# A change to a kernel

A Trainium2 kernel in raw Bass. Each change is traced through the code before it is run; then its result is given, and at the end why.

## The inputs

The reference program's inputs, by name, type and shape:

~~~text
x: float32 [8, 224, 1024]
ctx_2048: float32 [8, 750, 1024]
mask_BxS2_bk0: bool [8, 750]
L0_ffn_ln1_w: float32 [1024]
L0_ffn_ln2_w: float32 [1024]
L0_ffn_Wq: float32 [1024, 1024]
L0_ffn_Wk: float32 [1024, 1024]
L0_ffn_Wv: float32 [1024, 1024]
L0_ffn_Wo: float32 [1024, 1024]
L0_ffn_A: float32 [1024, 16]
L0_ffn_B: float32 [16, 4096]
L0_ffn_W_in_base: float32 [4096, 1024]
L0_ffn_W_up_base: float32 [4096, 1024]
L0_ffn_W_down: float32 [1024, 4096]
~~~

## The kernel

This version passes the check below. Parts that the changes do not touch are left out, as marked.

~~~python
from contextlib import ExitStack
import concourse.bass as bass
from concourse import mybir
from concourse.alu_op_type import AluOpType as ALU
F32 = mybir.dt.float32
F32R = mybir.dt.float32r
U8 = mybir.dt.uint8
ACT = mybir.ActivationFunctionType
AX = mybir.AxisListType
B, S, D, M = 8, 224, 1024, 750
FF, R, H, HD = 4096, 16, 16, 64
P = 128
T = B * S
TS = 112
NT = T // TS
DC = D // P
MC, MS = 6, M // 6
MH = -(-M // 4) * 2
MP = 2 * MH
HP = H // 2
NB = 4
BT = NT // NB
BW = T // NB
VW = H * R + R
# ... lines 25 to 31 left out
PASSES = ((0, 0), (0, 1), (1, 0))
def wait(eng, sem, n):
    if isinstance(n, int) and n <= 0:
        return
    eng.wait_ge(sem, n)
def wait_alone(eng, sem, n, passed):
    wait(eng, sem, n)
    if not isinstance(n, int):
        eng.sem_inc(passed, 1)
# ... lines 41 to 49 left out
def fold(nc, dram, keep, first):
    ctx = ExitStack()
    with ctx:
        sb = lambda n, s, d=F32: ctx.enter_context(nc.sbuf_tensor(n, s, d))
        pb = lambda n, s: ctx.enter_context(nc.psum_tensor(n, s, F32))
        sem = lambda n: ctx.enter_context(nc.semaphore(n))
# ... lines 56 to 58 left out
        GP = 4
# ... lines 60 to 107 left out
        def _(pool):
            nc.gpsimd.memset(keep["ident"][:], 0.0).then_inc(ident_zero, 1)
# ... lines 110 to 119 left out
            for h in range(BQ):
                pool.wait_ge(b_hi_ready, 3 * h + 3)
                nc.gpsimd.tensor_tensor(b_stack[32:32 + R, :], b_raw[32:32 + R, :], b_hi[32:32 + R, :].bitcast(F32),
                                        ALU.subtract).then_inc(b_split, 3)
# ... lines 124 to 128 left out
        def _(pe):
            pe.wait_ge(a_in, 16)
            for co in range(DC):
                if co % LC == 0:
                    pe.wait_ge(wo_in[co // LC], 16)
                for h in range(2):
                    last = nc.tensor.matmul(ps_woaT[0:R, h, :], a_sb[:, co, :], wo[:, co, h * 512:(h + 1) * 512],
                                            start=(co == 0), stop=(co == DC - 1))
            last.then_inc(woaT_done, 1)
            pe.wait_ge(woaT_ready, 1)
            pe.wait_ge(ident_ready, 1)
            for ci in range(DC):
                last = nc.tensor.transpose(ps_woa[:, ci, :], woaT[:, ci * P:(ci + 1) * P], keep["ident"][0:R, 0:R])
            last.then_inc(woa_done, 1)
            pe.wait_ge(woa_ready, 2)
            for hp in range(HP):
# ... lines 145 to 147 left out
                for h in range(2):
                    last = nc.tensor.matmul(ps_wvT[hp // GP * 2 + h][g * 2 * R:(g + 1) * 2 * R, :], woa[:, hp, :],
                                            wv[:, hp, h * 512:(h + 1) * 512], start=True, stop=True)
                if g == GP - 1:
                    last.then_inc(wvT_done, 1)
            for g in range(HP // GP):
                pe.wait_ge(wvT_ready, 2 * g + 2)
                for q in range(2):
                    wait(pe, wv_evac, 4 * (2 * g + q))
                    for c in range(4 * q, 4 * q + 4):
                        last = nc.tensor.transpose(ps_wv[:, c % 4 * P:(c % 4 + 1) * P], wvT[:, g, c * P:(c + 1) * P], keep["ident"][:])
                    last.then_inc(wv_done, 1)
        @block.scalar
        def _(act):
            def split_b(h):
# ... lines 163 to 165 left out
                for at, out in ((0, b_stack[0:R, :]), (32, b_hi[32:32 + R, :]), (64, b_stack[64:64 + R, :])):
                    nc.scalar.activation(out, b_raw[at:at + R, :], ACT.Copy).then_inc(b_hi_ready, 1)
# ... lines 168 to 171 left out
            for c in range(DC):
                nc.scalar.activation(wvx[:, c, H * R:VW], a_sb[:, c, :], ACT.Copy,
                                     scale=keep["ln2"][:, c:c + 1]).then_inc(wvx_full, 1)
            act.wait_ge(woaT_done, 1)
            nc.scalar.activation(woaT[:], ps_woaT[0:R].rearrange("p a n -> p (a n)"), ACT.Copy).then_inc(woaT_ready, 1)
            act.wait_ge(woa_zero, 1)
            act.wait_ge(woa_done, 1)
            nc.scalar.activation(woa[0:HD, :, 0:R], ps_woa[0:HD, :, :], ACT.Copy).then_inc(woa_ready, 1)
            nc.scalar.activation(woa[HD:P, :, R:2 * R], ps_woa[HD:P, :, :], ACT.Copy).then_inc(woa_ready, 1)
            split_b(2)
            for g in range(HP // GP):
                act.wait_ge(wvT_done, g + 1)
                for h in range(2):
                    nc.scalar.activation(wvT[:, g, h * 512:(h + 1) * 512], ps_wvT[2 * g + h][:], ACT.Copy).then_inc(wvT_ready, 1)
# ... lines 186 to 202 left out
class Context:
# ... lines 204 to 210 left out
    def load(self, sp, b=0, passed=None, chunks=range(DC)):
        for c in chunks:
            wait_alone(sp, self.lo, b * DC + (c - self.RING + 1), passed)
            sp.dma_start(self.raw[:, c % self.RING, :],
                         self.dram["ctxT"][bass.ds(b, 1), c].rearrange("o p m -> p (o m)")).then_inc(self.loaded[c % self.RING], 16)
    def split_high(self, act, b=0, chunks=range(DC)):
        for c in chunks:
            wait(act, self.loaded[c % self.RING], (b * (DC // self.RING) + (c // self.RING + 1)) * 16)
            wait(act, self.used, b * (2 * DC) + (c + 1 - DC))
            self.nc.scalar.activation(self.parts[:, c, 0, 0:M], self.raw[:, c % self.RING, :], ACT.Copy).then_inc(self.hi, 1)
# ... lines 221 to 225 left out
def cross(nc, dram, keep, first, weights):
    ctx = ExitStack()
    with ctx:
        sb = lambda n, s, d=F32: ctx.enter_context(nc.sbuf_tensor(n, s, d))
        pb = lambda n, s: ctx.enter_context(nc.psum_tensor(n, s, F32))
        sem = lambda n: ctx.enter_context(nc.semaphore(n))
# ... lines 232 to 239 left out
        prob = sb("prob", [TS, 2, MP])
# ... lines 241 to 246 left out
        vout = sb("vout", [TS, H, 2, R], F32R)
        low = sb("low", [TS, 2])
        total = sb("total", [TS, 2])
        rinv = sb("rinv", [TS, 1])
# ... lines 251 to 259 left out
        ps_s = pb("ps_s", [P, 2, 512])
        ps_r = pb("ps_r", [P, 2, 512])
        ps_t = [pb("ps_t0", [P, 2, 512]), pb("ps_t1", [P, 2, 512])]
# ... lines 263 to 274 left out
        passed = {n: sem("passed_" + n) for n in ("sp", "pool", "dve")}
        block = ctx.enter_context(nc.Block())
        def schedule(eng, step):
            def run(b, j, steady):
                def at(k):
                    return Tile(b, j + k) if steady or 0 <= 2 * b + j + k < NT else None
                at.step = Tile(b, j)
                step(at)
# ... lines 283 to 287 left out
            for t in range(NT - 2, NT + 2):
                run(t // 2, t % 2, False)
        @block.sync
        def _(sp):
            def load_cx(b):
                for m in range(MC):
                    wait_alone(sp, cx_lo, b * MC + (m - CXR + 1), passed["sp"])
                    sp.dma_start(ctx_raw[:, m % CXR, :], dram["ctx"][bass.ds(b, 1), m].rearrange("o p d -> p (o d)")).then_inc(cx_in[m % CXR], 16)
            def load_xa(t):
                wait_alone(sp, xn_ready, t.count() - 2, passed["sp"])
                sp.dma_start(xa[:, t.par, :], dram["x"][bass.ds(t.index * TS, TS), :]).then_inc(xa_in[t.par], 16)
            def load_xb(t):
                wait(sp, resid_ready, t.count() - 2)
                wait_alone(sp, z_ready, t.count() - 2, passed["sp"])
                sp.dma_start(xb[:, t.par, :], dram["x"][bass.ds(t.index * TS, TS), :]).then_inc(xb_in[t.par], 16)
            def load_mask(b):
                wait_alone(sp, bias_ready, b, passed["sp"])
                sp.dma_start(mask8[:], dram["mask"][bass.ds(b, 1), :].to_broadcast([TS, M])).then_inc(mask_in, 16)
            def batch(b, last):
                if not last:
# ... lines 308 to 310 left out
                if not last:
                    load_mask(b + 1)
                    load_xa(Tile(b, 3))
                    first.load(sp, b + 1, passed["sp"])
                load_xb(Tile(b, 1))
            load_mask(0)
            first.load(sp, chunks=range(first.RING, DC))
            batch(0, False)
# ... lines 319 to 325 stand in the diff
            nc.gpsimd.memset(bias[:, M:MP], -MASKED / CROSS_SCALE).then_inc(bias_pad, 1)
            def step(at):
                t, tm2 = at(1), at(-2)
                if t is not None and t.par == 0:
                    wait(pool, mask_in, (t.batch + 1) * 16)
                    wait(pool, bias_pad, 1)
                    wait_alone(pool, low_ready, t.batch * 2, passed["pool"])
                    nc.gpsimd.tensor_scalar(bias[:, 0:M], mask8[:], MASKED / CROSS_SCALE, -MASKED / CROSS_SCALE,
                                            ALU.mult, ALU.add).then_inc(bias_ready, 1)
                if t is None and tm2 is not None and at(-1) is None:
                    weights.scale(pool, 0, "ln1")
                if tm2 is not None:
                    wait(pool, resid_ready, tm2.count())
                    pool.dma_start(dram["resid"][bass.ds(tm2.index * TS, TS), :], resid[:]).then_inc(resid_out, 16)
                    wait(pool, zT_lo, tm2.count())
                    pool.dma_start(dram["zT"][:, bass.ds(tm2.index, 1)].rearrange("p o h c t -> p (o h) c t"),
                                   zT[:].bitcast(F32)).then_inc(zT_out, 16)
                    wait(pool, v_lo, tm2.count())
                    pool.dma_start(dram["v"][:, :, bass.ds(tm2.index, 1)].rearrange("q p o n -> p q (o n)"),
                                   vout[:].bitcast(F32).rearrange("p (q g) e r -> p q (g e r)", g=2)).then_inc(v_out, 16)
            schedule(pool, step)
            pool.wait_ge(resid_out, 16 * NT)
            pool.wait_ge(zT_out, 16 * NT)
            pool.wait_ge(v_out, 16 * NT)
        @block.tensor
        def _(pe):
            def step(at):
                t, t1, tm1, tm2 = at(0), at(1), at(-1), at(-2)
                def prob_transposed():
                    wait(pe, exp_done, tm1.count())
                    wait(pe, zT_lo, tm1.count() - 2)
                    for m in range(MC):
                        last = nc.tensor.transpose(ps_t[0][0:MS, m // 3, (m % 3) * TS:(m % 3 + 1) * TS],
                                                   prob[:, tm1.par, m * MS:(m + 1) * MS], keep["ident"][0:TS, 0:TS])
                    last.then_inc(pT_done, 1)
                if t is not None:
# ... lines 362 to 364 left out
                    for c in range(DC):
                        if t.par == 0:
                            wait(pe, ctT_lo, t.batch * DC + (c + 1))
                        for m in range(2):
                            for i, (u, v) in enumerate(PASSES):
                                last = nc.tensor.matmul(ps_s[0:TS, m, 0:MH], xnT[:, u, c, :], ctT[:, c, v, m * MH:(m + 1) * MH],
                                                        start=(c == 0 and i == 0), stop=(c == DC - 1 and i == 2))
                        last.then_inc(ctT_used, 1)
# ... lines 373 to 376 left out
                if t1 is not None:
# ... lines 378 to 380 left out
                    for c in range(DC):
                        last = nc.tensor.transpose(ps_t[1][:, c // 4, (c % 4) * TS:(c % 4 + 1) * TS],
                                                   xn[:, c * P:(c + 1) * P], keep["ident"][0:TS, 0:TS])
                    last.then_inc(xT_done, 1)
                if tm2 is not None:
                    wait(pe, z_ready, tm2.count())
                    wait(pe, pT_lo, tm2.count() + 1 if tm1 is not None else NT)
                    for c in range(DC):
                        last = nc.tensor.transpose(ps_t[0][:, c // 4, (c % 4) * TS:(c % 4 + 1) * TS],
                                                   z[:, c * P:(c + 1) * P], keep["ident"][0:TS, 0:TS])
                    last.then_inc(zT_done, 1)
                if tm1 is not None:
                    wait(pe, pT_lo, tm1.count())
                    wait(pe, x1_ready, tm1.count() - 1)
                    for m in range(MC):
                        if tm1.par == 0:
                            wait(pe, cx_lo, tm1.batch * MC + (m + 1))
                        for h in range(2):
                            for i, (u, v) in enumerate(PASSES):
                                last = nc.tensor.matmul(ps_r[0:TS, h, :], pT[:, u, m, :], cx[:, m, v, h * 512:(h + 1) * 512],
                                                        start=(m == 0 and i == 0), stop=(m == MC - 1 and i == 2))
                        last.then_inc(cx_used, 1)
                if tm2 is not None:
                    wait(pe, zT_lo, tm2.count())
                    wait(pe, xnT_lo, tm2.count() + 3 if t1 is not None else NT)
                    for c in range(DC):
                        for i, (u, v) in enumerate(PASSES):
                            last = nc.tensor.matmul(ps_t[1][0:TS, 0, 0:VW], zT[:, u, c, :], keep["wvx"][:, v, c, :],
                                                    start=(c == 0 and i == 0), stop=(c == DC - 1 and i == 2))
                    last.then_inc(v_done, 1)
            schedule(pe, step)
# ... lines 412 to 414 left out
        def _(act):
            def cx_high(b, ms):
                for m in ms:
                    wait(act, cx_in[m % CXR], (b * (MC // CXR) + (m // CXR + 1)) * 16)
                    wait(act, cx_used, b * (2 * MC) + (m + 1 - MC))
                    nc.scalar.activation(cx[:, m, 0, :], ctx_raw[:, m % CXR, :], ACT.Copy).then_inc(cx_hi, 1)
            def step(at):
# ... lines 422 to 428 left out
                if tm1 is not None:
                    wait(act, pT_done, tm1.count())
                    wait(act, cx_used, (tm1.count() - 1) * MC)
                    nc.scalar.activation(pT[:, 0].rearrange("p (a b) t -> p a (b t)", a=2),
                                         ps_t[0][0:MS, :, 0:3 * TS], ACT.Copy).then_inc(pT_hi, 1)
                if t1 is not None:
                    wait(act, xT_done, t1.count())
                    wait(act, ctT_used, (t1.count() - 1) * DC)
                    nc.scalar.activation(W4(xnT, 0), T4(ps_t[1]), ACT.Copy).then_inc(xnT_hi, 1)
# ... lines 438 to 441 left out
                if tm2 is not None:
# ... lines 443 to 445 left out
                    nc.scalar.activation(W4(zT, 0), T4(ps_t[0]), ACT.Copy).then_inc(zT_hi, 1)
# ... lines 447 to 450 left out
                if t is not None:
                    wait(act, low_ready, t.count())
                    wait(act, gain_ready, t.count() - 2)
                    nc.scalar.activation(prob[:, t.par, :], prob[:, t.par, :], ACT.Exp, bias=low[:, t.par:t.par + 1],
# ... lines 455 to 459 left out
                if tm1 is not None or at(2) is not None:
# ... lines 461 to 465 left out
                    wait(act, rstd_ready, at.step.count(extra=-1))
                    nc.scalar.activation(std[:], ve[:], ACT.Sqrt).then_inc(std_ready, 1)
                if tm2 is not None:
                    wait(act, v_done, tm2.count())
                    wait(act, v_out, (tm2.count() - 1) * 16)
                    nc.scalar.activation(vout[:, :, 0, :], ps_t[1][0:TS, 0, 0:H * R].rearrange("p (h r) -> p h r", r=R),
                                         ACT.Copy).then_inc(v_hi, 1)
                    nc.scalar.activation(keep["ha"][:, bass.ds(tm2.index, 1), :].rearrange("p o r -> p (o r)"),
                                         ps_t[1][0:TS, 0, H * R:VW], ACT.Copy).then_inc(ha_ready, 1)
            schedule(act, step)
        @block.vector
        def _(dve):
# ... lines 478 to 481 left out
            def step(at):
                t, t1, t2, tm1, tm2 = at(0), at(1), at(2), at(-1), at(-2)
                if t1 is not None or tm2 is not None:
                    wait(dve, std_ready, at.step.count(extra=-1))
                    nc.vector.reciprocal(rstd[:], std[:]).then_inc(rstd_ready, 1)
                    wait(dve, rstd_ready, at.step.count(extra=-1))
                if tm2 is not None:
                    wait(dve, zT_done, tm2.count() - 1)
                    nc.vector.tensor_scalar(z[:], xb[:, tm2.par, :], mv[:, 0:1], rstd[:, 1:2], ALU.subtract, ALU.mult).then_inc(z_ready, 1)
# ... lines 491 to 493 left out
                if t1 is not None:
                    wait(dve, xT_done, t1.count() - 1)
                    nc.vector.tensor_scalar(xn[:], xa[:, t1.par, :], x_mv[:, 0:1], rstd[:, 2:3],
                                            ALU.subtract, ALU.mult).then_inc(xn_ready, 1)
# ... lines 498 to 503 left out
                if tm1 is not None:
                    wait(dve, pT_hi, tm1.count())
                    nc.vector.tensor_tensor(pT[:, 1].rearrange("p (a b) t -> p a (b t)", a=2), ps_t[0][0:MS, :, 0:3 * TS],
                                            pT[:, 0].rearrange("p (a b) t -> p a (b t)", a=2).bitcast(F32), ALU.subtract).then_inc(pT_lo, 1)
                if t1 is not None:
                    wait(dve, xnT_hi, t1.count())
                    nc.vector.tensor_tensor(W4(xnT, 1), T4(ps_t[1]), W4(xnT, 0).bitcast(F32), ALU.subtract).then_inc(xnT_lo, 1)
# ... lines 511 to 514 left out
                if t is not None:
# ... lines 516 to 518 left out
                    wait_alone(dve, pT_done, t.count() - 2, passed["dve"])
                    nc.vector.tensor_tensor_reduce(out=prob[:, t.par, :].rearrange("p (a m) -> p a m", a=2),
                                                   in0=ps_s[0:TS, :, 0:MH], in1=bias[:].rearrange("p (a m) -> p a m", a=2),
                                                   scale=-CROSS_SCALE, scalar=FAR, op0=ALU.add, op1=ALU.min,
                                                   accum_out=low[:, t.par:t.par + 1]).then_inc(low_ready, 1)
                if tm2 is not None:
                    wait(dve, zT_hi, tm2.count())
                    nc.vector.tensor_tensor(W4(zT, 1), T4(ps_t[0]), W4(zT, 0).bitcast(F32), ALU.subtract).then_inc(zT_lo, 1)
                if t2 is not None:
# ... lines 528 to 531 left out
                    wait_alone(dve, xn_ready, t2.count() - 1, passed["dve"])
# ... lines 533 to 540 left out
                if tm1 is not None:
                    wait(dve, exp_done, tm1.count())
                    nc.vector.reciprocal(rinv[:], total[:, tm1.par:tm1.par + 1]).then_inc(rinv_ready, 1)
                    wait(dve, rinv_ready, tm1.count())
                    nc.vector.tensor_scalar(gain[:], rinv[:], keep["valid"][:, bass.ds(tm1.batch, 1)], None, ALU.mult).then_inc(gain_ready, 1)
# ... lines 546 to 555 left out
                    wait_alone(dve, z_ready, tm1.count() - 1, passed["dve"])
# ... lines 557 to 565 left out
                if tm2 is not None:
                    wait(dve, v_hi, tm2.count())
                    wait(dve, ha_ready, tm2.count())
                    nc.vector.tensor_tensor(vout[:, :, 1, :], ps_t[1][0:TS, 0, 0:H * R].rearrange("p (h r) -> p h r", r=R),
                                            vout[:, :, 0, :].bitcast(F32), ALU.subtract).then_inc(v_lo, 1)
            nc.vector.memset(ve[:], 1.0).then_inc(ve_start, 1)
            schedule(dve, step)
class Weights:
    def __init__(self, nc, dram, keep, sb, sem):
        self.nc, self.dram, self.keep = nc, dram, keep
# ... lines 576 to 579 left out
    def load(self, sp, n, names, row, passed):
        for i, name in enumerate(names):
            wait_alone(sp, self.lo, n * 2 + (i - 1), passed)
            sp.dma_start(self.raw[:, i], self.dram[name][bass.ds(row, 1)].rearrange("o p c n -> p (o c) n")).then_inc(self.loaded[i], 16)
# ... lines 584 to 588 left out
    def split_high(self, act, n, slot, i, use, used):
        wait(act, self.scaled, n * 2 + (i + 1))
        wait(act, use, used)
        self.nc.scalar.activation(self.parts[:, slot, i, 0], self.raw[:, i], ACT.Copy).then_inc(self.hi, 1)
# ... lines 593 to 595 left out
def self_attention(nc, dram, keep, weights, zz):
    ctx = ExitStack()
    with ctx:
        sb = lambda n, s, d=F32: ctx.enter_context(nc.sbuf_tensor(n, s, d))
        pb = lambda n, s: ctx.enter_context(nc.psum_tensor(n, s, F32))
        sem = lambda n: ctx.enter_context(nc.semaphore(n))
# ... lines 602 to 608 stand in the diff
        acc_all = sb("acc", [P, T])
        acc = acc_all[0:2 * R]
        low = sb("low2", [TS, UNITS, 2])
        total = sb("total2", [TS, UNITS, 2])
        rinv = sb("rinv2", [TS, UNITS, 2])
        tiles = lambda at, n: acc_all[0:TS, at * NT:(at + n) * NT].rearrange("p (t n) -> p t n", n=n)
        sums, mod, u = tiles(0, 2 * R), tiles(2 * R, R), tiles(3 * R, R)
# ... lines 616 to 622 stand in the diff
        zz_in = [sem(f"zz_in{i}") for i in range(NB)]
        z0_in = [sem(f"z0_in{i}") for i in range(DC // 2)]
        vb_in = [sem("vb_in0"), sem("vb_in1")]
        proj_done, qk_hi, qk_lo = (sem(n) for n in ("proj_done", "qk_hi", "qk_lo"))
        s_done, low_ready, exp_done, rinv_ready, prob_ready = (sem(n) for n in ("s_done", "low_ready2", "exp_done2", "rinv_ready2", "prob_ready"))
        pt_done, pt_hi, pt_lo, pv_done, o_added, zeroed, acc_zero = (sem(n) for n in ("pt_done", "pt_hi", "pt_lo", "pv_done", "o_added", "zeroed", "acc_zero"))
        sums_done, sums_ready, attn_ready, mod_ready, u_ready, u3_zero, u3_part, u3_ready, uT_done, uT_ready = (
            sem(n) for n in ("sums_done", "sums_ready", "attn_ready", "mod_ready", "u_ready", "u3_zero", "u3_part", "u3_ready", "uT_done", "uT_ready"))
        passed = {n: sem("passed_" + n) for n in ("sp", "pool", "dve")}
        block = ctx.enter_context(nc.Block())
        class Unit:
            def __init__(self, pair, x):
                self.pair = pair + x // 16 if x // 16 else pair
                self.x = x % 16
                self.blk, self.u = self.x // UNITS, self.x % UNITS
                self.bi, self.head = self.u // 2, self.u % 2
                self.spar = self.blk % 2
# ... lines 640 to 642 left out
            def step(self, off=0):
                return self.pair * NB + (self.blk + off)
        def schedule(eng, quarter):
# ... lines 646 to 654 left out
            for x in range(16):
                run(1, 1, x, True)
            with eng.Fori(2, HP - 1, 2) as pair:
                for x in range(16):
                    run(pair, 0, x, True)
                for x in range(16):
# ... lines 661 to 671 stand in the diff
                             dram["v"][bass.ds(pair, 1)].rearrange("o p t n -> p (o t) n")).then_inc(vb_in[ppar], 16)
            for i in range(DC // 2):
                sp.dma_start(zz[0][:, 0:BT, :, 2 * i:2 * i + 2].bitcast(F32),
                             dram["zT"][:, 0:BT, :, 2 * i:2 * i + 2]).then_inc(z0_in[i], 16)
            for i in range(1, NB):
                if i == NB - 1:
# ... lines 678 to 686 left out
            weights.load(sp, HP, ("w_in", "w_up"), 0, passed["sp"])
        @block.tensor
        def _(pe):
            def quarter(pair, ppar, x, at):
                blk, q = x // 4, x % 4
                if pair is not None:
                    i, half = q // 2, q % 2
                    if half == 0:
                        if isinstance(pair, int) and pair == 0 and blk:
# ... lines 696 to 702 stand in the diff
                        for n, (a, b) in enumerate(PASSES):
                            last = nc.tensor.matmul(ps_p[i][:, 0:BW], w[:, ppar, i, a, c, :], zz[blk // 2][:, blk % 2 * BT:(blk % 2 + 1) * BT, b, c, :],
                                                    start=(c == 0 and n == 0), stop=(c == DC - 1 and n == 2))
                    if half:
                        last.then_inc(proj_done, 1)
# ... lines 708 to 722 stand in the diff
                    wait(pe, prob_ready, t.count * 2)
                    wait(pe, pt_lo, t.count - 2)
                    for n, (qt, kt) in enumerate(((0, 0), (1, 0), (1, 1))):
                        last = nc.tensor.transpose(ps_t[t.u % 2][0:TS, n * TS:(n + 1) * TS],
                                                   prob[:, t.u, qt, kt * TS:(kt + 1) * TS], keep["ident"][0:TS, 0:TS])
                    last.then_inc(pt_done, 1)
                v, vpar = at(PV)
                if v is not None:
                    wait(pe, pt_lo, v.count)
                    if v.x == 0:
                        wait(pe, vb_in[vpar], (v.pair - vpar) * 8 + 16)
                    if v.head == 0:
                        wait(pe, o_added, v.pair * 8 + (v.x // 2 - 1))
                    for n, (kt, b) in enumerate(((0, 0), (1, 0), (0, 1), (1, 1))):
                        last = nc.tensor.matmul(ps_o[v.bi][0:2 * R, 0:S],
                                                vb[:, vpar, v.blk * BT + v.bi * 2 + kt, v.head, :],
                                                probT[:, v.u % 2, b, (1 - kt):(3 if kt == 0 else 4):(1 if kt == 0 else 3), :],
                                                start=(v.head == 0 and n == 0), stop=(v.head == 1 and n == 3))
                    last.then_inc(pv_done, 1)
            schedule(pe, quarter)
            pe.wait_ge(o_added, 8 * HP)
            for t in range(NT):
                last = nc.tensor.transpose(ps_s[0][0:TS, t * 2 * R:(t + 1) * 2 * R], acc[:, t * TS:(t + 1) * TS],
                                           keep["ident"][0:2 * R, 0:2 * R])
            last.then_inc(sums_done, 1)
            pe.wait_ge(u3_ready, 3)
            for t in range(NT):
                if t % BT == 0:
                    wait(pe, uT_ready, t // BT - 1)
                last = nc.tensor.transpose(ps_p[t // BT % 2][0:96, t % BT * TS:(t % BT + 1) * TS], u3[:, t, :],
                                           keep["ident"][0:TS, 0:TS])
                if t % BT == BT - 1:
                    last.then_inc(uT_done, 1)
        @block.scalar
        def _(act):
            def split_high(pair, ppar, i):
                weights.split_high(act, pair, ppar, i, proj_done, (pair - 1) * (2 * NB))
            def quarter(pair, ppar, x, at):
                blk, q = x // 4, x % 4
                if pair is not None and q % 2 == 1:
# ... lines 763 to 769 stand in the diff
                    wait(act, zeroed, 2)
                    wait(act, pv_done, t.count - 2)
                    nc.scalar.activation(probT[:, t.u % 2, 0, 1:4, :].rearrange("p b t -> p (b t)"),
                                         ps_t[t.u % 2][0:TS, 0:3 * TS], ACT.Copy).then_inc(pt_hi, 1)
                s, _ = at(SC)
                if s is not None:
                    wait(act, rinv_ready, s.count - UNITS)
                    for qt in range(2):
                        wait(act, low_ready, (s.count - 1) * 2 + (qt + 1))
                        kw = (qt + 1) * TS
                        nc.scalar.activation(prob[:, s.u, qt, 0:kw], prob[:, s.u, qt, 0:kw], ACT.Exp,
                                             bias=low[:, s.u, qt:qt + 1], scale=-1.0,
                                             accum_out=total[:, s.u, qt:qt + 1]).then_inc(exp_done, 1)
                if pair is not None and x in (4, 6):
                    split_high(pair + 1, 1 - ppar, (x - 4) // 2)
            split_high(0, 0, 0)
            split_high(0, 0, 1)
            schedule(act, quarter)
            act.wait_ge(attn_ready, 1)
            nc.scalar.activation(mod, mod, ACT.Tanh).then_inc(mod_ready, 1)
            for i in range(NB):
                act.wait_ge(uT_done, i + 1)
                nc.scalar.activation(uT[:, i * BW:(i + 1) * BW], ps_p[i % 2][0:96, 0:BW], ACT.Copy).then_inc(uT_ready, 1)
        @block.gpsimd
        def _(pool):
            nc.gpsimd.memset(probT[:, 0, :, 0, :].bitcast(F32), 0.0).then_inc(zeroed, 1)
            nc.gpsimd.memset(probT[:, 1, :, 0, :].bitcast(F32), 0.0).then_inc(zeroed, 1)
            with pool.Fori(1, HP) as pair:
                weights.scale(pool, pair, "ln1")
            weights.scale(pool, HP, "ln2")
        @block.vector
        def _(dve):
            def split_low(pair, ppar, i):
                weights.split_low(dve, pair, ppar, i)
            def quarter(pair, ppar, x, at):
# ... lines 805 to 813 stand in the diff
                    wait(dve, acc_zero, 1)
                    wait_alone(dve, pt_done, s.count - UNITS, passed["dve"])
                    for qt in range(2):
                        kw = (qt + 1) * TS
                        nc.vector.tensor_tensor_reduce(out=prob[:, s.u, qt, 0:kw], in0=ps_s[s.u % 2][0:TS, qt * S:qt * S + kw],
                                                       in1=keep["causal"][:, S - kw:S], scale=-SELF_SCALE, scalar=FAR,
                                                       op0=ALU.add, op1=ALU.min,
                                                       accum_out=low[:, s.u, qt:qt + 1]).then_inc(low_ready, 1)
                t, _ = at(PT)
                if t is not None:
                    wait(dve, pt_hi, t.count)
                    nc.vector.tensor_tensor(probT[:, t.u % 2, 1, 1:4, :].rearrange("p b t -> p (b t)"),
                                            ps_t[t.u % 2][0:TS, 0:3 * TS],
                                            probT[:, t.u % 2, 0, 1:4, :].rearrange("p b t -> p (b t)").bitcast(F32),
                                            ALU.subtract).then_inc(pt_lo, 1)
                v, _ = at(PV)
                if v is not None and v.head == 1:
                    wait(dve, pv_done, v.count)
                    wait(dve, acc_zero, 1)
                    cols = slice((v.blk * BT + v.bi * 2) * TS, (v.blk * BT + v.bi * 2 + 2) * TS)
                    nc.vector.tensor_tensor(acc[:, cols], ps_o[v.bi][0:2 * R, 0:S], acc[:, cols], ALU.add).then_inc(o_added, 1)
                if s is not None:
                    wait(dve, exp_done, s.count * 2)
                    nc.vector.reciprocal(rinv[:, s.u], total[:, s.u]).then_inc(rinv_ready, 1)
                    wait(dve, rinv_ready, s.count)
                    for qt in range(2):
                        kw = (qt + 1) * TS
                        nc.vector.tensor_scalar(prob[:, s.u, qt, 0:kw], prob[:, s.u, qt, 0:kw], rinv[:, s.u, qt:qt + 1],
                                                None, ALU.mult).then_inc(prob_ready, 1)
                if pair is not None and x in (4, 6):
                    split_low(pair + 1, 1 - ppar, (x - 4) // 2)
            split_low(0, 0, 0)
            split_low(0, 0, 1)
            nc.vector.memset(acc[:], 0.0).then_inc(acc_zero, 1)
            schedule(dve, quarter)
            dve.wait_ge(sums_done, 1)
            nc.vector.memset(u3, 0.0).then_inc(u3_zero, 1)
            nc.vector.tensor_copy(acc_all[0:TS, 0:2 * R * NT], ps_s[0][0:TS, :]).then_inc(sums_ready, 1)
            dve.wait_ge(sums_ready, 1)
            nc.vector.tensor_tensor(mod, sums[:, :, 0:R], sums[:, :, R:2 * R], ALU.add).then_inc(attn_ready, 1)
            dve.wait_ge(mod_ready, 1)
            nc.vector.scalar_tensor_tensor(out=u, in0=mod, scalar=MOD_SCALE, in1=keep["ha"][:], op0=ALU.mult,
                                           op1=ALU.mult).then_inc(u_ready, 1)
            dve.wait_ge(u_ready, 1)
            nc.vector.tensor_copy(u_hi[:], u).then_inc(u3_part, 1)
            dve.wait_ge(u3_part, 1)
            dve.wait_ge(u3_zero, 1)
            for i in range(2):
                nc.vector.tensor_copy(u3[:, :, 32 * i:32 * i + R], u_hi[:].bitcast(F32)).then_inc(u3_ready, 1)
            nc.vector.tensor_sub(u3[:, :, 64:64 + R], u, u_hi[:].bitcast(F32)).then_inc(u3_ready, 1)
def ffn(nc, dram, keep, weights, zh):
    ctx = ExitStack()
    with ctx:
        sb = lambda n, s, d=F32: ctx.enter_context(nc.sbuf_tensor(n, s, d))
        pb = lambda n, s: ctx.enter_context(nc.psum_tensor(n, s, F32))
        sem = lambda n: ctx.enter_context(nc.semaphore(n))
        HT = T // 2
        BLK = HT // BW
        JT = HT // P
        G = 4
        gu, gu_lo = weights.parts, weights.lo
# ... lines 875 to 878 left out
        gate = sb("gate", [P, 2, BW])
        prod = sb("prod", [P, 2, BW])
        hid = sb("hid", [P, G, 2, HT], F32R)
        acc = sb("out_acc", [P, JT, D])
        ps_g = [pb("ps_g0", [P, 512]), pb("ps_g1", [P, 512])]
        ps_u = [pb("ps_u0", [P, 512]), pb("ps_u1", [P, 512])]
        ps_d = [pb(f"ps_d{i}", [P, 512]) for i in range(4)]
# ... lines 886 to 892 left out
        ADDS = JT * 2
        passed = {n: sem("passed_" + n) for n in ("sp", "pool", "dve")}
        block = ctx.enter_context(nc.Block())
        def schedule(eng, step, down):
            def turn(base, half, first):
                for k in range(G):
                    step(base + k, k, half)
# ... lines 900 to 907 left out
        def _(sp):
            def load(n, f, k):
                if not (isinstance(n, int) and n == 0):
                    weights.load(sp, n + HP, ("w_in", "w_up"), f, passed["sp"])
                wait_alone(sp, gate_done, (n - 1) * BLK, passed["sp"])
                sp.dma_start(bs[:, k % 2].bitcast(F32), dram["b_stack"][bass.ds(f, 1)].rearrange("o k n -> (o k) n")).then_inc(bs_in[k % 2], 16)
                wait_alone(sp, wd_lo, n, passed["sp"])
                sp.dma_start(wd_raw[:], dram["w_down"][bass.ds(f, 1)].rearrange("o p d -> (o p) d")).then_inc(wd_in, 16)
            for half in range(2):
                rows = slice(half * HT, (half + 1) * HT)
                load(half * NF, 0, 0)
# ... lines 919 to 923 left out
                load(half * NF + 1, 1, 1)
# ... lines 925 to 928 left out
                sp.dma_start(acc[:], dram["resid"][rows, :].rearrange("(j p) d -> p j d", p=P)).then_inc(acc_in, 16)
                for k in range(2, G):
                    load(half * NF + k, k, k)
                with sp.Fori(G, NF - G + 1, G) as f:
                    for k in range(G):
                        load(f + (half * NF + k), f + k, k)
            load(2 * NF, 0, 0)
# ... lines 936 to 940 left out
        def _(pool):
            with pool.Fori(1, 2 * NF + 1) as n:
                weights.scale(pool, n + HP, "ln2")
        @block.tensor
        def _(pe):
            def step(n, k, half):
                wait(pe, gu_lo, n * 2 + (2 * HP + 2))
                wait(pe, bs_in[k % 2], n * 8 + (2 - k % 2) * 8)
                for b in range(BLK):
                    if k == 0 and half:
                        wait(pe, zh_in[b], 16)
                    z = lambda part, c: zh[:, b * BT:(b + 1) * BT, part, c, :]
                    wait(pe, silu_ready, n * BLK + (b - 1))
                    for c in range(DC):
                        for i, (u, v) in enumerate(PASSES):
                            nc.tensor.matmul(ps_g[b][:, 0:BW], gu[:, k % 2, 0, u, c, :], z(v, c), start=(c == 0 and i == 0), stop=False)
                    nc.tensor.matmul(ps_g[b][:, 0:BW], bs[:, k % 2, :], uT[:, half * HT + b * BW:half * HT + (b + 1) * BW], start=False, stop=True).then_inc(gate_done, 1)
                    wait(pe, prod_ready, n * BLK + (b - 1))
                    for c in range(DC):
                        for i, (u, v) in enumerate(PASSES):
                            last = nc.tensor.matmul(ps_u[b][:, 0:BW], gu[:, k % 2, 1, u, c, :], z(v, c),
                                                    start=(c == 0 and i == 0), stop=(c == DC - 1 and i == 2))
                    last.then_inc(up_done, 1)
            def down(n, k, half):
                wait(pe, wd_lo, n + 2)
                wait(pe, hid_lo, n * BLK + 2 * BLK)
                for at in range(ADDS):
                    j, h = at // 2, at % 2
                    wait(pe, added, n * JT + (at - 3))
                    for g in range(2):
                        for i, (u, v) in enumerate(PASSES):
                            last = nc.tensor.matmul(ps_d[(k // 2 * ADDS + at) % 4][:], hid[:, k + g, u, j * P:(j + 1) * P],
                                                    wd[:, k + g, v, h * 512:(h + 1) * 512],
                                                    start=(g == 0 and i == 0), stop=(g == 1 and i == 2))
                    last.then_inc(down_done, 1)
            schedule(pe, step, down)
        @block.scalar
        def _(act):
            def split(n, k):
                for i in range(2):
                    weights.split_high(act, n + HP, k % 2, i, up_done if i else gate_done, (n - 1) * BLK)
            def split_down(n, k):
                wait(act, wd_in, n * 16 + 16)
                wait(act, down_done, n * JT - (k % 2 + 2) * JT)
                nc.scalar.activation(wd[:, k, 0], wd_raw[:], ACT.Copy).then_inc(wd_hi, 1)
            def step(n, k, half):
                split(n + 1, (k + 1) % G)
                for b in range(BLK):
                    wait(act, gate_done, n * BLK + (b + 1))
                    wait(act, prod_ready, n * BLK + (b - 1))
                    nc.scalar.activation(gate[:, b], ps_g[b][:, 0:BW], ACT.Silu).then_inc(silu_ready, 1)
                    if b == 0:
                        split_down(n + 1, (k + 1) % G)
                    wait(act, prod_ready, n * BLK + (b + 1))
                    wait(act, down_done, n * JT - (k % 2 + 2) * JT)
                    nc.scalar.activation(hid[:, k, 0, b * BW:(b + 1) * BW], prod[:, b], ACT.Copy).then_inc(hid_hi, 1)
            split_down(0, 0)
            schedule(act, step, lambda *a: None)
        @block.vector
        def _(dve):
            def split(n, k):
                for i in range(2):
                    weights.split_low(dve, n + HP, k % 2, i)
# ... lines 1004 to 1006 left out
            def step(n, k, half):
                split(n + 1, (k + 1) % G)
                for b in range(BLK):
                    wait(dve, up_done, n * BLK + (b + 1))
                    wait(dve, silu_ready, n * BLK + (b + 1))
                    wait(dve, hid_lo, n * BLK + (b - 1))
                    nc.vector.tensor_tensor(prod[:, b], gate[:, b], ps_u[b][:, 0:BW], ALU.mult).then_inc(prod_ready, 1)
                    if b == 0:
                        split_down(n + 1, (k + 1) % G)
                    wait(dve, hid_hi, n * BLK + (b + 1))
                    nc.vector.tensor_sub(hid[:, k, 1, b * BW:(b + 1) * BW], prod[:, b],
                                         hid[:, k, 0, b * BW:(b + 1) * BW].bitcast(F32)).then_inc(hid_lo, 1)
# ... lines 1019 to 1026 left out
            schedule(dve, step, down)
def program(nc, dram):
    ctx = ExitStack()
    with ctx:
        sb = lambda n, s, d=F32: ctx.enter_context(nc.sbuf_tensor(n, s, d))
# ... lines 1032 to 1037 left out
        sem = lambda n: ctx.enter_context(nc.semaphore(n))
        keep = {
            "ident": sb("ident", [P, P]),
            "causal": sb("causal", [TS, S]),
            "ln1": sb("ln1", [P, DC]),
            "ln2": sb("ln2", [P, DC]),
            "ha": sb("ha", [TS, NT, R]),
        }
        weights = Weights(nc, dram, keep, sb, sem)
        with ExitStack() as inner:
# ... lines 1048 to 1051 left out
            keep["xa_in"] = [inner.enter_context(nc.semaphore(f"xa_in{i}")) for i in range(2)]
# ... lines 1053 to 1055 left out
        weights.parts = sb("w", [P, 2, 2, 2, DC, P], F32R)
# ... lines 1057 to 1061 left out
def kernel(**inputs):
# ... lines 1063 to 1086 left out
    dram = {k: nc.dram_tensor("in_" + k, v.shape, mybir.dt.from_np(v.dtype), kind="ExternalInput").ap() for k, v in laid.items()}
    dram["out"] = nc.dram_tensor("out", (T, D), F32, kind="ExternalOutput").ap()
# ... lines 1089 to 1091 left out
~~~

## The check

Each version is built for the chip and then run in the instruction-level simulator with its race detector on. The run must end, and the outputs must be finite and agree with the reference within bounds. A version can fail by a data race, a semaphore race, a deadlock, NaN or inf, wrong values, a read of memory that it has not written, or a refusal by the build. The simulator fills memory that was never written with NaN and refuses most reads of bytes that still belong to an earlier tile.

## Change 1, to the kernel above

~~~diff
--- before.py
+++ after.py
@@ -319,7 +319,7 @@
             with sp.Fori(1, B - 1) as b:
                 batch(b, False)
             batch(B - 1, True)
-            weights.load(sp, 0, ("wq", "wk"), 0, None)
+            weights.load(sp, 0, ("wk", "wq"), 0, None)
         @block.gpsimd
         def _(pool):
             nc.gpsimd.memset(ctT[:, :, :, M:MP].bitcast(F32), 0.0).then_inc(pad_ready, 1)
@@ -602,7 +602,9 @@
         UNITS = 4
         STEPS = HP * NB
         w, w_lo = weights.parts, weights.lo
-        qk = sb("qk", [P, 2, 2, 2, BW], F32R)
+        q_stack = sb("q_stack", [P, 2, 2, BW], F32R)
+        k_high = sb("k_high", [P, 2, 2, BW], F32R)
+        k_low = sb("k_low", [HD, 2, 2, BW], F32R)
         vb = sb("vb", [TS, 2, NT, 2, 2 * R], F32R)
         prob = sb("prob2", [TS, UNITS, 2, S])
         probT = sb("probT", [TS, 2, 2, 4, TS], F32R)
@@ -616,7 +618,7 @@
         u3 = prob[:].rearrange("p u q k -> p (u q k)")[:, 0:NT * 96].rearrange("p (t n) -> p t n", n=96)
         u_hi = sb("u_hi", [TS, NT, R], F32R)
         uT = keep["uT"]
-        ps_p = [pb("ps_q", [P, 512]), pb("ps_k", [P, 512])]
+        ps_p = [pb("ps_k", [P, 512]), pb("ps_q", [P, 512])]
         ps_s = [pb("ps_s0", [P, 512]), pb("ps_s1", [P, 512])]
         ps_t = [pb("ps_pt0", [P, 512]), pb("ps_pt1", [P, 512])]
         ps_o = [pb("ps_o0", [P, 512]), pb("ps_o1", [P, 512])]
@@ -661,11 +663,12 @@
                     run(pair + 1, 1, x, True)
             for x in range(UNITS + 3):
                 run(HP, 0, x, False)
+        HIGH, LOW = 6, 4
         SC, PT, PV = -UNITS, -UNITS - 2, -UNITS - 3
         @block.sync
         def _(sp):
             def load_w(pair):
-                weights.load(sp, pair, ("wq", "wk"), pair, passed["sp"])
+                weights.load(sp, pair, ("wk", "wq"), pair, passed["sp"])
             def load_v(pair, ppar):
                 wait_alone(sp, pv_done, (pair - 1) * 16, passed["sp"])
                 sp.dma_start(vb[:, ppar].bitcast(F32).rearrange("p t g n -> p t (g n)"),
@@ -696,7 +699,8 @@
                             wait(pe, zz_in[blk], 16)
                         if blk == 0:
                             wait(pe, w_lo, pair * 2 + (i + 1))
-                        wait(pe, qk_lo, pair * (2 * NB) + (2 * blk + i - 1))
+                        wait(pe, qk_hi, pair * (HIGH * NB) + (HIGH * (blk - 1) + (HIGH if i else 4)))
+                        wait(pe, qk_lo, pair * (LOW * NB) + (LOW * (blk - 1) + 2 * (i + 1)))
                     for c in range(half * DC // 2, (half + 1) * DC // 2):
                         if isinstance(pair, int) and pair == 0 and x < 2 and c % 2 == 0:
                             wait(pe, z0_in[c // 2], 16)
@@ -708,15 +712,15 @@
                 s, _ = at(SC)
                 if s is not None:
                     if s.u == 0:
-                        wait(pe, qk_lo, s.step(1) * 2)
+                        wait(pe, qk_lo, s.step(1) * LOW)
                     wait(pe, low_ready, (s.count - 2) * 2)
-                    rows = slice(s.head * HD, (s.head + 1) * HD)
+                    queries = q_stack[:, s.spar, s.head, s.bi * S:(s.bi + 1) * S]
+                    keys = slice(s.bi * S, (s.bi + 1) * S)
                     for qt in range(2):
-                        for n, (a, b) in enumerate(PASSES):
-                            last = nc.tensor.matmul(ps_s[s.u % 2][0:TS, qt * S:(qt + 1) * S],
-                                                    qk[rows, s.spar, 0, a, s.bi * S + qt * TS:s.bi * S + (qt + 1) * TS],
-                                                    qk[rows, s.spar, 1, b, s.bi * S:(s.bi + 1) * S],
-                                                    start=(n == 0), stop=(n == 2))
+                        nc.tensor.matmul(ps_s[s.u % 2][0:TS, qt * S:(qt + 1) * S], queries[:, qt * TS:(qt + 1) * TS],
+                                         k_high[:, s.spar, s.head, keys], start=True, stop=False)
+                        last = nc.tensor.matmul(ps_s[s.u % 2][0:TS, qt * S:(qt + 1) * S], queries[0:HD, qt * TS:(qt + 1) * TS],
+                                                k_low[:, s.spar, s.head, keys], start=False, stop=True)
                     last.then_inc(s_done, 1)
                 t, _ = at(PT)
                 if t is not None:
@@ -763,7 +767,10 @@
                     i = q // 2
                     wait(act, proj_done, pair * (2 * NB) + (2 * blk + i + 1))
                     wait(act, s_done, pair * 16 + (blk - 1) * 4)
-                    nc.scalar.activation(qk[:, blk % 2, i, 0], ps_p[i][:, 0:BW], ACT.Copy).then_inc(qk_hi, 1)
+                    for h in range(2):
+                        rows = ps_p[i][h * HD:(h + 1) * HD, 0:BW]
+                        for out in ([q_stack[0:HD]] if i else [k_high[0:HD], k_high[HD:P]]):
+                            nc.scalar.activation(out[:, blk % 2, h], rows, ACT.Copy).then_inc(qk_hi, 1)
                 t, _ = at(PT)
                 if t is not None:
                     wait(act, pt_done, t.count)
@@ -805,9 +812,11 @@
                 blk, q = x // 4, x % 4
                 if pair is not None and q % 2 == 1:
                     i = q // 2
-                    wait(dve, qk_hi, pair * (2 * NB) + (2 * blk + i + 1))
-                    nc.vector.tensor_tensor(qk[:, blk % 2, i, 1], ps_p[i][:, 0:BW], qk[:, blk % 2, i, 0].bitcast(F32),
-                                            ALU.subtract).then_inc(qk_lo, 1)
+                    for h in range(2):
+                        wait(dve, qk_hi, pair * (HIGH * NB) + (HIGH * blk + (4 + h + 1 if i else 2 * (h + 1))))
+                        high, out = (q_stack, q_stack[HD:P]) if i else (k_high, k_low[:])
+                        nc.vector.tensor_tensor(out[:, blk % 2, h], ps_p[i][h * HD:(h + 1) * HD, 0:BW],
+                                                high[0:HD, blk % 2, h].bitcast(F32), ALU.subtract).then_inc(qk_lo, 1)
                 s, _ = at(SC)
                 if s is not None:
                     wait(dve, s_done, s.count)
~~~

### Trace

1. Hunks in order.
 - Line 319 and `load_w`: the order becomes `("wk", "wq")`, so weight index i=0 is now the keys.
 - Line 602: `qk` is replaced by `q_stack`, `k_high` and `k_low`, all F32R in SBUF.
 - Line 616: `ps_p` becomes `[ps_k, ps_q]`.
 - Line 661: `HIGH, LOW = 6, 4`.
 - Line 696: the PE wait before a projection becomes two waits, on `qk_hi` and `qk_lo`.
 - Line 708: the scores use two matmuls per `qt`, with a new `qk_lo` threshold.
 - Line 763: ACT makes 2 copies per head for keys and 1 for queries.
 - Line 805: DVE makes one subtract per head.

2. Weight order. `weights.load(sp, 0, ("wk", "wq"), 0, None)` and `load_w` agree. The PE uses `w[:, ppar, i, a, c, :]` into `ps_p[i]`, so i=0 gives keys in `ps_k` and i=1 gives queries in `ps_q`. ACT and DVE take `if i` as queries. Each load still fills `raw[:, 0]` and `raw[:, 1]` with equal shapes. Closed.

3. Semaphore totals per block. ACT at i=0: two heads times `[k_high[0:HD], k_high[HD:P]]` is 4 increments. At i=1: two heads times one is 2. Sum 6 = `HIGH`. DVE: 2 + 2 = 4 = `LOW`. Four blocks per pair give 24 and 16.

4. Does the PE overwrite `ps_p[i]` too early?
 - Pair 0, blk 0, i=0: `qk_hi` threshold -6+4 = -2, `qk_lo` -4+2 = -2; both skipped on a fresh bank.
 - Pair 0, blk 1, i=0: 4 and 2, exactly the key copies and subtracts of blk 0. For i=1: 6 and 4, all of blk 0.
 - Pair 3, blk 0, i=0: 72-2 = 70 and 48-2 = 46; after blk 3 of pair 2 the keys stand at 66+4 = 70 and 44+2 = 46.
 - Pair 7, blk 3, i=1: 168+12+6 = 186 and 112+8+4 = 124, which is the end of blk 2.
 Each threshold names the last reader of that bank, so the overwrite is ordered.

5. Does DVE read a high part before it is written? Keys wait for `HIGH * blk + 2 * (h + 1)`: 2 after both copies of head 0, 4 after both of head 1. Queries wait for 5 and 6. The in-order ACT stream raises them in that order. Since DVE waits for the second key copy too, `qk_lo` reaching `s.step(1) * LOW` covers both halves of `k_high`. For pair 0, blk 0 this is 4; for pair 7, blk 3 it is 128, the total of 8*16. Closed.

6. Reuse of the parity slot. ACT waits `s_done, pair * 16 + (blk - 1) * 4` before writing slot `blk % 2`. For pair 0, blk 2 that is 4, the four units of blk 0. `s_done` is on the last matmul of a unit, and the Trainium skill's TensorE page states that matmuls complete in program order. DVE writes the low halves only after ACT's increments, so it follows the same wait. The slot is free when written.

7. Can ACT and DVE collide in `ps_p[i]`? DVE for h=0 reads partitions 0:64 while ACT may read 64:128 for h=1. These share a bank but not a 32-partition quadrant. The Trainium skill's PSUM page says different quadrants of one bank may be accessed together, and measured such pairs clean. For the same h, ACT has finished. PE waits for both engines. No conflict.

8. Operand legality. `out` slices start at partition 0 or 64, and PSUM rows at 0 or 64. The DVE subtract has one PSUM input and one SBUF input, so it has neither two PSUM inputs nor two SBUF inputs in different quadrants. `k_low` has HD partitions and is written at 0:64, matching `queries[0:HD]`. The matmuls contract 128 and then 64 rows, both from partition 0, into `ps_s[0:TS]`, 224 columns.

9. Arithmetic. The first matmul gives qh·kh + ql·kh from `[qh; ql]` against `[kh; kh]`; the second adds qh·kl. This is the set in `PASSES`. `start=True` is on the first matmul of each `qt` group, and `qt=0` is finished before `qt=1` clears the bank's bits. Values are right. No unwritten row is read: `q_stack[0:HD]` comes from ACT, `q_stack[HD:P]` from DVE, for both heads.

10. Does the added memory fit? Old `qk`: 2*2*2*448*4 = 14336 B per partition. New: three tensors of 2*2*448*4 = 7168 each, 21504 B. `k_low` has only 64 partitions, but the bytes are still reserved on every partition. Growth is 7168 B.

11. The buffers live during this phase, in bytes per partition, from printed shapes and uses.
 - `w` [P,2,2,2,8,128]: 32768. Raw weights, two of 8*128 fp32: 8192. Running 40960.
 - `zz[0]` and `zz[1]`, each two blocks of 4 tiles by 2 parts by 8 by 112: 57344 each, 114688. Both are read in every pair through `zz[blk // 2]`. Running 155648.
 - `vb` 2*16*2*32*4 = 8192: 163840.
 - `prob` 4*2*224*4, `probT` 2*2*4*112*4 and `acc` 1792*4 are 7168 each: 185344.
 - `u_hi` 1024, `uT` 1792*4 = 7168: 193536.
 - `ident` 512, `causal` 896, `ha` 1024, `ln1` and `ln2` 64, `low`, `total` and `rinv` 96: 196128.
 With the old `qk`: 210464. With the new three: 217632.

12. Against the limit. The Trainium skill's SBUF page gives 224 KiB active minus 16 KiB of DMA-descriptor scratch, so 208 KiB = 212992 B usable. The old total leaves 2528 B; the new one is 4640 B over, before any unprinted tensor. `u3` laid over `prob` and `sums` over `acc` add no bytes and agree with a phase that has little room. The `zz` and `uT` allocations are in left-out lines, but their sizes follow from the slices used. A changed scratch reservation would also be unseen; no printed line shows one.

13. Weighing. Waits, slot reuse, bank sharing and arithmetic all hold. The one fault is capacity, met while `self_attention` allocates its SBUF tensors, before anything runs. The forecast is that the build finds no space for the split tensors; the remaining doubt is the exact size the builder leaves usable.

Verdict before the run: the build refuses it (chance of passing: 25 in 100).

### Result

The version was refused by the build.

~~~text
AssertionError: ran out of SBUF while allocating tensor acc (dt.float32[128, 1792]); need 7168B, have 3488B (base=225856, top=229344)
  line 1098, in kernel: program(nc, dram)
  line 1069, in program: self_attention(nc, dram, keep, weights, (z_first, z_last))
  line 611, in self_attention: acc_all = sb("acc", [P, T])
  line 599, in <lambda>: sb = lambda n, s, d=F32: ctx.enter_context(nc.sbuf_tensor(n, s, d))
~~~

## Trying a fix

Steps 10 to 12 found this fault. `base=225856` and `top=229344` leave 3488 B where `acc` needs 7168 B; `k_low` reserved 7168 B on all partitions. Their `uT`, counted as 7168 B, is idle until `uT_done`, so its first `HD` rows can hold `k_low`.

~~~diff
--- before.py
+++ after.py
@@ -605,5 +605,5 @@
         q_stack = sb("q_stack", [P, 2, 2, BW], F32R)
         k_high = sb("k_high", [P, 2, 2, BW], F32R)
-        k_low = sb("k_low", [HD, 2, 2, BW], F32R)
+        k_low = keep["uT"][0:HD, 0:T].rearrange("p (s h n) -> p s h n", s=2, h=2)
         vb = sb("vb", [TS, 2, NT, 2, 2 * R], F32R)
         prob = sb("prob2", [TS, UNITS, 2, S])
~~~

The patch removes 7168 B, so `acc` starts at 218688 and ends at 225856; the three small tensors and `u_hi` add 1120 B, ending at 226976, below `top`. The view has exactly 2 * 2 * `BW` = `T` columns. ACT writes `uT` only after `uT_done`, which the PE raises behind every score matmul. The remaining risks are the dtype and allocation of `uT` on left-out lines, likely F32R with bytes of its own, and a fault in the new scores that the build hid. Chance of passing: 85 in 100.

The patched version passed the check.

The run confirms that the build accepts the total and that the outputs stay within bounds with `k_low` laid over `uT`; the patched version was not run on a chip. The patch cures the fault and keeps all of the change. It gives up free use of `uT` during the pairs: the first 64 rows now belong to the key low parts. The dtype and allocation of `uT` stand on left-out lines, which the forecast marked as likely.

## Why change 1 failed

An SBUF tensor costs its free-dimension bytes on all 128 partitions, however few rows it names, and every tensor of the phase must fit under the top. The Trainium skill's SBUF page gives the 224 KiB and the scratch taken from it; the reservation on all partitions is the allocator's rule. Before the change the single `qk` left at most 2368 B after `u_hi`, and that room protected these lines.

On a chip. The build refuses this version, so no program exists and nothing reaches a chip.

The trace in hindsight. The forecast was right, for the right cause. Steps 10 and 12 decide the case and hold in kind. One detail of step 13 missed: it forecast no space for the split tensors, but these were allocated, and a tensor after them was refused. Step 11 rested on left-out allocations for `zz`, `uT` and the raw weights. Its list before `acc` comes to 209344 B; with the 16384 B scratch that is 225728, only 128 B under the printed base. The printed top is 32 B under 224 KiB. Together these 160 B turn the 4640 B excess of step 12 into 4800 B, and its 2528 B of earlier room into at most 2368 B. The failing version was never run, so its result said nothing of steps 2 to 9. The patched version keeps its waits, its bank sharing and its arithmetic, and passed the check.

To carry over. When a change adds, enlarges or splits SBUF tensors, add up the bytes per partition of all that is allocated together, later allocations included, and charge a tensor of fewer rows its full free-dimension bytes on all 128 partitions.
